# A change to a kernel

A Trainium2 kernel in raw Bass. Each change is traced through the code before it is run; then its result is given, and at the end why.

## The inputs

From the reference program:

~~~python
kernel_name = 'mk_conv_preact_d4_conv_nchw64_r2_c9aec5'
~~~

The reference program's inputs, by name, type and shape:

~~~text
x: float32 [4, 32, 96, 96]
L0_conv_w_qkv: float32 [96, 32]
L0_conv_rel_h: float32 [1, 14, 1, 4]
L0_conv_rel_w: float32 [1, 1, 14, 4]
L1_conv_W_ih: float32 [512, 32]
L1_conv_W_hh: float32 [512, 128]
L1_conv_b_ih: float32 [512]
L1_conv_b_hh: float32 [512]
L1_conv_W_lin: float32 [32, 128]
L1_conv_b_lin: float32 [32]
L2_conv_p_w: float32 [18, 32, 3, 3]
L2_conv_p_b: float32 [18]
L2_conv_m_w: float32 [9, 32, 3, 3]
L2_conv_m_b: float32 [9]
L2_conv_conv_w: float32 [32, 32, 3, 3]
L3_conv_M: float32 [8, 8]
~~~

## The kernel

This version passes the check below. Parts that the changes do not touch are left out, as marked.

~~~python
import itertools
from contextlib import ExitStack
import concourse.bass as bass
from concourse import mybir
F32 = mybir.dt.float32
BF16 = mybir.dt.bfloat16
I32 = mybir.dt.int32
U32 = mybir.dt.uint32
ALU = mybir.AluOpType
ACT = mybir.ActivationFunctionType
AX = mybir.AxisListType
P = 128
B, C, H, W = 4, 32, 96, 96
J = 4
R = H // J
HALO = 3
XR = R + 2 * HALO
GN_EPS = 1e-5
BLOCK = 8
WIN = BLOCK + 2 * HALO
HEADS = 4
D = C // HEADS
NB = 6
KEYS = WIN * WIN
HKEYS = KEYS // 2
HWIN = WIN // 2
QS = BLOCK * BLOCK
SCOLS = NB * BLOCK + 2 * HALO
NTERM = 6
ROWS = NTERM * 2 * D
NT = R // BLOCK
NG = 2 * NT
NU = NG * J
KR = 4
SLOTS = (3, 2, 2, 2)
PSLOTS = 4
K_TERMS = (slice(0, 3), slice(3, 5), slice(5, 6))
STORES = 6
HID = 128
CHUNKS = ((0, 8), (8, 24), (24, 48), (48, 96))
CHUNK = max(b - a for a, b in CHUNKS)
LIN = 8
GATE_OF = (1, 2, 0, 3)
BOTH_GATE_OF = (2, 0, 1, 3)
WARM = 4
HIST = 16
NTAP = 9
PADW = W + 2
NOFF = 2 * NTAP
NOUT = NOFF + NTAP
BLK = 32
NCOL = W // BLK
TROWS = R + 2
TABLE = TROWS * PADW * J
MROWS = 8
CH = MROWS * NCOL
OFFSET_ROWS = ((4, 8, 8, 4), (8, 8, 8), (8, 8, 8), (8, 8, 8))
CHUNK_OF = [(p, sum(rows[:m]), rows[m]) for p, rows in enumerate(OFFSET_ROWS) for m in range(len(rows))]
CHUNKS_UPTO = [sum(len(rows) for rows in OFFSET_ROWS[:p]) for p in range(B + 1)]
UNITS = R * NCOL
UNIT_AT = [(n, u) for n, (_, _, rows) in enumerate(CHUNK_OF) for u in range(rows * NCOL)]
GUNITS = NCOL
NGRP = UNITS // GUNITS
GN = GUNITS * BLK
ADDS = 2
NADD = NGRP // ADDS
SLOTS2 = 4
RING = 6
TURNS = [(r, r + 1) for r in range(1, R + 2, 2)] + [(0,)]
HIGH_ORDER = [i + 1 - 2 * (i % 2) for i in range(len(TURNS) - 2)] + [len(TURNS) - 2]
HIGH_AT = {i: n + 1 for n, i in enumerate(HIGH_ORDER)}
TSTORES = ((1, 4, 2, 2), (4, 9, 4, 6), (9, 17, 8, 10), (17, 24, 12, 12), (24, 26, 13, 13), (0, 1, 14, 13))
BS = 8
PAIR = 2 * BS
NPAIR = W // PAIR
FIRST = 4
HALVES = ((0, FIRST), (FIRST, NPAIR))
USES = ((("q", 0), ("o", 0), ("o", 1)), (("k", 0), ("k", 1)), (("v", 0), ("v", 1)), (("v", 2),))
def use_at(G, b, s):
    if s >= len(USES[b]):
        return None
    kind, i = USES[b][s]
    of = {"q": G + 2, "k": G + 2, "v": G + 1, "o": G - 1}[kind]
    return (kind, of, i) if 0 <= of < NG else None
def last_use(G, b, s):
    if s:
        return use_at(G, b, s - 1)
    return use_at(G, b - 1, 2) if b else None
def misc_order():
    order = []
# ... lines 91 to 95 left out
    for U in range(NU):
        for s in range(3):
            if s == 2 and U + 2 < NU:
                order.append(("max", U + 2, 0))
            if use_at(U // J, U % J, s):
                order.append(use_at(U // J, U % J, s))
    return order + [("o", NG - 1, 0), ("o", NG - 1, 1)]
MISC = misc_order()
NM = len(MISC)
MISC_NUMBER = {use: n for n, use in enumerate(MISC)}
def prep_points(p):
    return TABLE_POINTS + 2 * len(OFFSET_ROWS[p])
def due_parts():
    stages = [(6 + 3 * NU + W + prep_points(0), 0)]
    for p in range(1, B):
        stages += [(6 + 3 * NU, ATTENDED[p]), (W, STEPPED[p]), (prep_points(p), PREPARED[p])]
    stages += [(NT + 1, SHARED[0]), (NT + 1, SHARED[1]), (REST[0], SHARED[1] + REST[0]), (NT + 1, SHARED[2]),
               (REST[1] - FLUSH, B * UNITS), (FLUSH, B * UNITS)]
    due, done = [], 0
    for n, upto in stages:
        due += [PARTS * done + PARTS * (upto - done) * (i + 1) // n for i in range(n)]
        done = upto
    return due
def first_point(due, units):
    return next(i for i, n in enumerate(due) if n >= PARTS * units)
def convolution_points(due):
    convolve_at, add_at = [], []
    for k in range(B * NGRP):
        at = first_point(due, GUNITS * (k + 1)) + 2
        if k % ADDS == 0 and k:
            at = max(at, add_at[-1] + 1)
        convolve_at.append(at)
        if k % ADDS == ADDS - 1:
            add_at.append(at + 2)
    return convolve_at, add_at
PARTS = 3
TABLE_POINTS = 4
FLUSH = 8
ATTENDED = (0, 28, 95, 167)
STEPPED = (0, 59, 127, 199)
PREPARED = (0, 66, 138, 210)
SHARED = (213, 216, 230)
REST = (10, 58 + FLUSH)
DUE = due_parts()
CONVOLVE_AT, ADD_AT = convolution_points(DUE)
def network(nc, x_in, l0, l1, l2, l3, out):
# ... lines 142 to 145 left out
    tables = [nc.dram_tensor(f"sample_table{p}", [TABLE, 4 * C], F32, kind="Internal").ap() for p in range(B)]
    k_parts = nc.dram_tensor("k_parts", [2, P, NTERM, NB * KEYS], BF16, kind="Internal").ap()
    q_parts = nc.dram_tensor("q_parts", [2, P, NTERM, NB * 2 * QS], BF16, kind="Internal").ap()
    x_parts = nc.dram_tensor("x_parts", [P, 3, W, R], BF16, kind="Internal").ap()
    ctx = ExitStack()
    with ctx:
        def sb(name, shape, dt=F32, where=ctx):
            return where.enter_context(nc.sbuf_tensor(name, shape, dt))
        def sem(name):
            return ctx.enter_context(nc.semaphore(name))
# ... lines 156 to 194 left out
        with ExitStack() as a0:
            strip = sb("strip", [P, 2, WIN, SCOLS], where=a0)
            xwin = sb("xwin", [P, NB, KEYS], where=a0)
            k32 = sb("k32", [P, NB, KEYS], where=a0)
            kp = sb("kp", [P, 3, NB, KEYS], BF16, where=a0)
            q32 = sb("q32", [P, NB, 2, QS], where=a0)
            qp = sb("qp", [P, 3, NB, 2, QS], BF16, where=a0)
            kst = sb("kst", [P, KR, 2, NB, KEYS], BF16, where=a0)
            qst = sb("qst", [P, KR, 2, NB, 2, QS], BF16, where=a0)
            v = sb("v", [HKEYS, 2, NB * 2, J, HEADS, D + 1], where=a0)
            pt = sb("pt", [HKEYS, PSLOTS, 2, 2, 2 * QS], where=a0)
            mx = sb("mx", [P, 2, 2, NB], where=a0)
            mparts = sb("mparts", [2 * NB, 2, 2, P], BF16, where=a0)
# ... lines 208 to 212 left out
            part = sb("part", [P, 3, CHUNK, R], BF16, where=a1)
            sig = sb("sig", [HID, 3, W], where=a1)
            gc = sb("gc", [HID, 2, W], where=a1)
            prod = sb("prod", [HID, 2, W], where=a1)
            tcell = sb("tcell", [HID, W], where=a1)
            hist = sb("hist", [HID, HIST, W], where=a1)
            ones = sb("ones", [96, 2 * W], BF16, where=a1)
            whh = sb("whh", [HID, 4 * HID], where=a1)
            wlin = sb("wlin", [HID, C], where=a1)
        with ExitStack() as a2:
            near = sb("near", [P, TROWS + 1, PADW + 1], where=a2)
            tab = sb("tab", [PADW, TROWS, J, 4 * C], where=a2)
            base = sb("base", [P, UNITS, NOFF], where=a2)
            cw = sb("cw", [P, NTAP, J * BLK], where=a2)
            ot = sb("ot", [P, CH * BLK], where=a2)
            raw = sb("raw", [P, CH, BLK], where=a2)
            pos = sb("pos", [P, CH, NOFF], where=a2)
            posi = sb("posi", [P, CH, NOFF], I32, where=a2)
            flo = sb("flo", [P, CH, NOFF], where=a2)
            gt = sb("gt", [P, CH, NOFF], where=a2)
            frac = sb("frac", [P, CH, NOFF], where=a2)
            rest = sb("rest", [P, CH, NOFF], where=a2)
            mask = sb("mask", [P, CH, NTAP], where=a2)
            mx0 = sb("mx0", [P, CH, NTAP], where=a2)
            mx1 = sb("mx1", [P, CH, NTAP], where=a2)
        with ExitStack() as a3:
            xr = sb("xr", [P, 2, NPAIR, P], where=a3)
            xt = sb("xt", [P, 2, NPAIR, P], where=a3)
        bank0 = ctx.enter_context(nc.psum_tensor("bank0", [P, 512], F32))
        gates_all = ctx.enter_context(nc.psum_tensor("gates", [P, 2048], F32))
        last = [ctx.enter_context(nc.psum_tensor(f"bank{i}", [P, 512], F32)) for i in range(5, 8)]
        bank = [bank0[:, :]] + [gates_all[:, 512 * i:512 * (i + 1)] for i in range(4)] + [b[:, :] for b in last]
        out_ps = [bank[0][:, ADDS * GN * i:ADDS * GN * (i + 1)] for i in range(2)]
        mean_ps = bank[0][:, 2 * ADDS * GN:2 * ADDS * GN + 1]
        var_ps = bank[0][:, 2 * ADDS * GN + 1:2 * ADDS * GN + 2]
        s_ps = bank[1:3]
        st_ps = bank[3:6]
        pv_ps = bank[6]
        misc_ps = bank[7]
        last_ps = (bank[7], bank[1])
        gate = [bank[1 + n][:, 0:2 * W] for n in range(4)]
        warm_ps = bank[7][:, 0:2 * W]
        weight_ps = bank[5][:, 0:GUNITS * NTAP * 4]
        sum_ps = bank[5][:, GUNITS * NTAP * 4:GUNITS * NTAP * 4 + NTAP * C].rearrange("p (n c) -> p n c", c=C)
        lin_ps = [bank[5 if p == 0 else 7][:, 0:LIN * R] for p in range(B)]
        turn_ps = bank[1:5]
        off_ps = bank[6:8]
        t_ps = bank[1:3]
        o_ps = bank[3:5]
        x_loaded = [[sem(f"x_loaded{p}{i}") for i in range(3)] for p in range(B)]
        quart_in = sem("quart_in")
        consts_in = sem("consts_in")
        later_in = sem("later_in")
        temps_in = sem("temps_in")
        pool_step = sem("pool_step")
        weights_ready = sem("weights_ready")
        fills_set = sem("fills_set")
        pool_passed = sem("pool_passed")
        pv_zero = sem("pv_zero")
        stats_done = sem("stats_done")
        gn_aggr = sem("gn_aggr")
        gn_mean = sem("gn_mean")
        gn_step = sem("gn_step")
        gn_dev = sem("gn_dev")
        gn_var = sem("gn_var")
        gn_std = sem("gn_std")
        gn_ready = sem("gn_ready")
        edges_zero = sem("edges_zero")
        pads_mean = sem("pads_mean")
        ones_set = sem("ones_set")
        ones_in = sem("ones_in")
        strip_ready = sem("strip_ready")
        win_ready = sem("win_ready")
        misc_done = sem("misc_done")
        k32_ready = sem("k32_ready")
        k_cast = sem("k_cast")
        k_rest = sem("k_rest")
        k_split = sem("k_split")
        q32_ready = sem("q32_ready")
        q_cast = sem("q_cast")
        q_rest = sem("q_rest")
        q_split = sem("q_split")
        v_ready = sem("v_ready")
        parts_stored = [sem(f"parts_stored{i}") for i in range(2)]
# ... lines 297 to 363 left out
        MATH = 21
        FIRST_CONSTS = 7
        LATER_CONSTS = 7
        TEMPS = 6
        def wait(eng, s, value):
            if value > 0:
                eng.wait_ge(s, value)
        def windows_of(strip_rows):
            (part, parts), (row, rows), (col, _) = strip_rows.ap
            return bass.AP(strip_rows.tensor, strip_rows.offset, [[part, parts], [BLOCK * col, NB], [row, rows], [col, WIN]])
        def image(p):
            return x[:, p, HALO:HALO + R, :]
        block = ctx.enter_context(nc.Block())
        @block.sync
        def _(sp):
            def load_x(p):
                for i in range(3):
                    rows = slice((0, 11, 19)[i], (11, 19, XR)[i])
                    sp.dma_start(x[:, p, rows, :], x_in[p, :, rows, :]).then_inc(x_loaded[p][i], 16)
            def store_k(p, G, i):
                GG = NG * p + G
                sp.wait_ge(*((k_cast, 2 * GG + i + 1) if i < 2 else (k_split, GG + 1)))
                terms = K_TERMS[i]
                sp.dma_start(k_parts[G % 2, :, terms, :],
                             kp[:, i].rearrange("p b n -> p (b n)").unsqueeze(1).to_broadcast(
                                 [P, terms.stop - terms.start, NB * KEYS])).then_inc(parts_stored[G % 2], 16)
            def store_q(p, G):
                sp.wait_ge(q_split, NG * p + G + 1)
                for terms in K_TERMS:
                    sp.dma_start(q_parts[G % 2, :, terms, :],
                                 qp[:, 0:terms.stop - terms.start].rearrange("p i b s q -> p i (b s q)")).then_inc(parts_stored[G % 2], 16)
            def stacks_free(p, G):
                for j in range(KR):
                    wait(sp, stacked[j], 32 * (NG * p + G - 1))
            def load_stack(p, U):
                G, j = U // J, U % J
                sp.wait_ge(parts_stored[G % 2], 16 * STORES * (NG // 2 * p + G // 2 + 1))
                wait(sp, st_done, NB * (NU * p + U - KR + 1))
                for stack, parts in ((kst[0:ROWS, j].rearrange("p a k n -> p a (k n)"), k_parts),
                                     (qst[0:ROWS, j].rearrange("p a k s q -> p a (k s q)"), q_parts)):
                    sp.dma_start(stack, parts[G % 2, C * j:C * (j + 1)].rearrange("(g r) t n -> (r t) g n", r=2 * D)).then_inc(
                        stacked[j], 16)
            def place_maxima(p, U):
                sp.wait_ge(m_split, 2 * (NU * p + U + 1))
                for i in range(2):
                    sp.dma_start(qst[ROWS + i:ROWS + i + 1, U % KR], mparts[0:2 * NB, U % 2, i, :]).then_inc(m_placed[U % KR], 16)
# ... lines 410 to 436 left out
            def sequence_parts(p):
                sp.wait_ge(x_added, 2 * NG * (p + 1))
                for dst, src in ((whh[:, :], w_hh), (wlin[:, :], w_lin)):
                    sp.dma_start(dst, src).then_inc(steps_in, 16)
                for k, (first, last) in enumerate(CHUNKS):
                    n = len(CHUNKS) * p + k
                    sp.wait_ge(part_ready, n + 1)
                    sp.dma_start(x_parts[:, :, first:last, :], part[:, :, 0:last - first, :]).then_inc(parts_out, 16)
                    sp.wait_ge(parts_out, 16 * (n + 1))
                    for row, piece in enumerate((0, 1, 2, 0)):
                        sp.dma_start(xs[C * row:C * (row + 1), :, first:last, :].rearrange("c j t f -> c j (t f)"),
                                     x_parts[:, piece, first:last, :].rearrange("(j c) t f -> c j (t f)", j=J)).then_inc(xs_in[k], 16)
            def prepare(p):
                sp.wait_ge(lin_added, W // LIN * (p + 1))
                wait(sp, tab_stored, 16 * len(TSTORES) * p)
                sp.dma_start(base[:, :, :].rearrange("p u n -> p (u n)"), pix_base).then_inc(base_in, 16)
                sp.dma_start(cw[:, :, :].rearrange("p t o -> p (t o)"), conv_w).then_inc(taps_in, 16)
                sp.dma_start(x[C:P, p, HALO - 1, :], x[0:P - C, p, HALO + R - 1, :]).then_inc(halo_in, 16)
                sp.dma_start(x[0:P - C, p, HALO + R, :], x[C:P, p, HALO, :]).then_inc(halo_in, 16)
                rows_of = tables[p].rearrange("(s r j) k -> s r (j k)", s=PADW, j=J)
                for a, b, low, high in TSTORES:
                    sp.wait_ge(tab_low, len(TURNS) * p + low)
                    sp.wait_ge(tab_high, (len(TURNS) - 1) * p + high)
                    sp.dma_start(rows_of[:, a:b, :], tab[:, a:b].rearrange("s r j k -> s r (j k)")).then_inc(tab_stored, 16)
            def store_rows(p):
                for r in range(NT):
                    sp.wait_ge(row_added, 2 * (NT * p + r + 1))
                    sp.dma_start(out[p, :, BS * r:BS * (r + 1), :], image(p)[:, BS * r:BS * (r + 1), :]).then_inc(out_stored, 16)
# ... lines 465 to 482 left out
        def _(pool):
            n = 0
            def then(ins):
                nonlocal n
                ins.then_inc(pool_step, 1)
                n += 1
                pool.wait_ge(pool_step, n)
            pool.memset(eps[:, :], GN_EPS).then_inc(fills_set, 1)
            pool.wait_ge(temps_in, 16 * TEMPS)
            pool.wait_ge(q_split, 2)
            then(pool.tensor_copy(wb[:, :], wih))
            then(pool.tensor_tensor(wih, wih, wb[:, :], ALU.subtract))
            then(pool.tensor_copy(wa[0:96, :], wb[0:96, :]))
            then(pool.tensor_copy(wb[:, :], wih))
            then(pool.tensor_copy(wa[96:128, :], wb[96:128, :]))
            then(pool.tensor_tensor(wih, wih, wb[:, :], ALU.subtract))
            then(pool.tensor_copy(wb[0:32, :], wih[0:32, :]))
            then(pool.memset(wb[96:128, :], 0.0))
            then(pool.tensor_tensor(bias_a[0:96], bias_a[0:96], bias_b[0:96], ALU.add))
            then(pool.tensor_copy(bw[0:96, :], bias_a[0:96]))
            then(pool.tensor_tensor(bias_a[0:96], bias_a[0:96], bw[0:96, :], ALU.subtract))
            then(pool.tensor_copy(bw[32:64, :], bias_a[32:64]))
            then(pool.tensor_copy(bw[64:96, :], bias_a[64:96]))
            then(pool.tensor_tensor(bias_a[64:96], bias_a[64:96], bw[64:96, :], ALU.subtract))
            then(pool.tensor_copy(bw[64:96, :], bias_a[64:96]))
            then(pool.tensor_tensor(kron[:, :], ml, mr, ALU.mult))
# ... lines 509 to 525 left out
        def _(act):
# ... lines 527 to 533 left out
            def normalise():
                nonlocal gn_count
                act.wait_ge(gn_var, gn_count + 1)
                act.activation(std[:, :], var_ps, ACT.Sqrt, bias=eps[:, :]).then_inc(gn_std, 1)
                gn_count += 1
                act.wait_ge(gn_ready, gn_count)
            def attention(p):
                def windows(G):
                    act.wait_ge(strip_ready, NG * p + G + 1)
                    if G > 0:
                        act.wait_ge(misc_done, NM * p + MISC_NUMBER["v", G - 1, 2] + 1)
                    elif p > 0:
                        act.wait_ge(misc_done, NM * (p - 1) + MISC_NUMBER["v", NG - 1, 2] + 1)
                    act.activation(xwin[:, :, :].rearrange("p b (i j) -> p b i j", j=WIN), windows_of(strip[:, G % 2]),
                                   ACT.Copy).then_inc(win_ready, 1)
                def read_q(G):
                    GG = NG * p + G
                    act.wait_ge(misc_done, NM * p + MISC_NUMBER["q", G, 0] + 1)
                    wait(act, q_split, GG)
                    for slot in range(2):
                        act.activation(q32[:, :, slot, :].rearrange("p k (i j) -> p k i j", j=BLOCK),
                                       misc_ps[:, 0:NB * QS].rearrange("p (i k j) -> p k i j", k=NB, j=BLOCK),
                                       ACT.Copy, scale=hmask[:, slot:slot + 1]).then_inc(q32_ready, 1)
                def cast_q(G, i):
                    GG = NG * p + G
                    if i == 0:
                        wait(act, parts_stored[(GG - 1) % 2], 16 * STORES * ((GG - 1) // 2 + 1))
                        act.wait_ge(q32_ready, 2 * GG + 2)
                    else:
                        act.wait_ge(q_rest, GG + 1)
                    act.activation(qp[:, i], q32[:, :, :, :], ACT.Copy).then_inc(q_cast, 1)
                def cast_k(G, i):
                    GG = NG * p + G
                    if i == 0:
                        wait(act, parts_stored[(GG - 1) % 2], 16 * STORES * ((GG - 1) // 2 + 1))
                        act.wait_ge(k32_ready, 2 * GG + 2)
                    else:
                        act.wait_ge(k_rest, GG + 1)
                    act.activation(kp[:, i], k32[:, :, :], ACT.Copy).then_inc(k_cast, 1)
                def read_v(G, i):
                    act.wait_ge(misc_done, NM * p + MISC_NUMBER["v", G, i] + 1)
                    if NG * p + G >= 2:
                        act.wait_ge(pv_done, NB * (NU * p + J * (G - 1)))
                    act.activation(v[:, G % 2, 4 * i:4 * i + 4, :, :, 0:D].rearrange("p t b h d -> p t (b h) d"),
                                   misc_ps[0:HKEYS, :].rearrange("p (t m d) -> p t m d", t=4, d=D), ACT.Copy).then_inc(v_ready, 1)
                def read_o(G, i):
                    GG = NG * p + G
                    act.wait_ge(misc_done, NM * p + MISC_NUMBER["o", G, i] + 1)
                    wait(act, x_added, 2 * (GG - 1) + i + 1)
                    rows = last_ps[i] if G == NG - 1 else misc_ps
                    act.activation(sums_in[:, i].rearrange("p k n -> p (k n)"), rows[:, 0:NB * QS], ACT.Copy).then_inc(sums_in_done, 1)
                def exps(U, blk):
                    n = NB * (NU * p + U) + blk
                    act.wait_ge(st_done, n + 1)
                    wait(act, pv_done, n - PSLOTS + 1)
                    act.activation(pt[:, n % PSLOTS].rearrange("p a c n -> p (a c n)"), st_ps[n % SLOTS[p]][0:HKEYS, :],
                                   ACT.Exp).then_inc(exp_done, 1)
# ... lines 591 to 609 left out
                for U in range(NU):
                    G, b = U // J, U % J
                    for s in range(3):
                        exps(U, 2 * s)
                        exps(U, 2 * s + 1)
                        use = last_use(G, b, s)
                        if use and use[0] == "q":
                            read_q(use[1])
                        if use and use[0] == "o":
                            read_o(use[1], use[2])
                        if use and use[0] == "v":
                            read_v(use[1], use[2])
                        if (b, s) == (0, 0) and G + 1 < NG:
                            windows(G + 1)
# ... lines 624 to 634 left out
            def lstm(p):
                def cast_part(k, i):
                    n = len(CHUNKS) * p + k
                    T = CHUNKS[k][1] - CHUNKS[k][0]
                    if i == 0:
                        act.wait_ge(y_ready, n + 1)
                    else:
                        act.wait_ge(y_rest, n + 1)
                    act.activation(part[:, i, 0:T], xn[:, 0:T], ACT.Copy).then_inc(part_cast, 1)
# ... lines 644 to 649 left out
                for t in range(W):
                    tt = W * p + t
                    h, late = W * (t % 2), W * ((t + 1) % 2)
                    if p == 0:
# ... lines 654 to 660 left out
                        act.activation(sig[:, 2, :], gate[3][:, late:late + W], ACT.Sigmoid).then_inc(o_act, 1)
                    else:
                        act.wait_ge(g_done, tt + 1)
                        act.activation(gc[:, 0, :], gate[0][:, h:h + W], ACT.Tanh)
# ... lines 665 to 674 left out
            def prepare(p):
                def near_rows(a, b):
                    act.activation(near[:, a:b, 1:1 + W], x[:, p, HALO - 1 + a:HALO - 1 + b, :], ACT.Identity,
                                   bias=shift[:, p % 2, 2:3], scale=rstd[:, p % 2, 2:3]).then_inc(near_ready, 1)
                def low(i):
                    rows = [r for r in TURNS[i] if r < TROWS]
                    if i % 2 == 0 or i not in HIGH_AT:
                        act.wait_ge(tab_turned, len(TURNS) * p + i + 1)
                    else:
                        act.wait_ge(tab_high, (len(TURNS) - 1) * p + HIGH_AT[i])
                    act.activation(tab[:, rows[0]:rows[-1] + 1, :, 0:2 * C],
                                   turn_ps[i % 4][0:PADW, 0:2 * P * len(rows)].rearrange("p (r j k) -> p r j k", j=J, k=2 * C),
                                   ACT.Copy).then_inc(tab_low, 1)
                def offsets(n):
                    wait(act, raw_done, n)
                    cols = CHUNK_OF[n][2] * NCOL * BLK // 2
                    for half in range(2):
                        act.wait_ge(off_done, 2 * n + half + 1)
                        act.activation(ot[:, cols * half:cols * (half + 1)], off_ps[half][:, 0:cols], ACT.Identity,
                                       bias=obias[:, 0:1]).then_inc(off_out, 1)
                def masks(n):
                    N = CHUNK_OF[n][2] * NCOL
                    act.wait_ge(raw_done, n + 1)
                    wait(act, chain, MATH * n)
                    act.activation(mask[:, 0:N, :], raw[:, 0:N, NOFF:NOUT], ACT.Sigmoid).then_inc(mask_done, 1)
# ... lines 700 to 714 left out
                def normed(r):
                    n = NT * p + r
                    wait(act, row_turned, n - 1)
                    rows = x[:, p, HALO + BS * r:HALO + BS * (r + 1), :].rearrange("p h (c w) -> p c h w", w=PAIR)
                    act.activation(xr[:, r % 2].rearrange("p c (h w) -> p c h w", w=PAIR), rows, ACT.Identity,
                                   bias=shift[:, p % 2, 3:4], scale=rstd[:, p % 2, 3:4]).then_inc(row_normed, 1)
                def evacuate(r):
                    n = NT * p + r
                    act.wait_ge(row_turned, n + 1)
                    wait(act, row_multiplied, n - 1)
                    for i, (a, b) in enumerate(HALVES):
                        act.activation(xt[:, r % 2, a:b, :], t_ps[i][:, 0:P * (b - a)].rearrange("p (c n) -> p c n", n=P),
                                       ACT.Copy).then_inc(turned_out, 1)
# ... lines 728 to 740 left out
        def _(dve):
# ... lines 742 to 746 left out
            def combine(p, kind, records):
# ... lines 748 to 750 left out
                dve.wait_ge(stats_done, records_made)
                of = conv_stats[:, p, 0:6 * records] if kind == 3 else stats[:, par, kind, 0:6 * records]
                dve.bn_aggr(mv[:, :], of).then_inc(gn_aggr, 1)
                dve.wait_ge(gn_mean, i + 1)
                dve.tensor_copy(mean[:, par, kind:kind + 1], mean_ps).then_inc(gn_step, 1)
                dve.wait_ge(gn_step, 3 * i + 1)
                dve.tensor_tensor(dev[:, :], mv[:, 0:1], mean[:, par, kind:kind + 1], ALU.subtract).then_inc(gn_step, 1)
                dve.wait_ge(gn_step, 3 * i + 2)
                dve.scalar_tensor_tensor(out=var[:, :], in0=dev[:, :], scalar=dev[:, 0:1], in1=mv[:, 1:2],
# ... lines 760 to 767 left out
            def record(p, kind, k, pixels):
                nonlocal records_made
                to = conv_stats[:, p, 6 * k:6 * k + 6] if kind == 3 else stats[:, p % 2, kind, 6 * k:6 * k + 6]
                dve.bn_stats(to, pixels).then_inc(stats_done, 1)
                records_made += 1
            def weigh(uu):
                slot, (chunk, at) = uu % RING, UNIT_AT[uu]
                if uu % GUNITS == 0:
                    wait(dve, weighted, 2 * uu)
                    dve.tensor_copy(weight_ps, weight[:, chunk % SLOTS2, at:at + GUNITS].rearrange("p u n k -> p (u n k)")).then_inc(
                        weights_placed, 1)
                dve.wait_ge(gathered[slot], 16 * NTAP * (uu // RING + 1))
                dve.wait_ge(weights_placed, uu // GUNITS + 1)
                col = NTAP * 4 * (uu % GUNITS)
                w = weight_ps[:, col:col + NTAP * 4].rearrange("p (n k) -> p n k", k=4)
                corners = got[:, slot, :, 0:3 * C].rearrange("p n (k c) -> p n k c", c=C)
# ... lines 784 to 786 left out
            def add_corners(uu):
                slot = uu % RING
                dve.wait_ge(weighted, 2 * uu + 2)
                dve.tensor_tensor(sum_ps, sum_ps, got[:, slot, :, 2 * C:3 * C], ALU.add).then_inc(corners_added, 1)
                dve.wait_ge(corners_added, 2 * uu + 1)
                dve.tensor_tensor(sum_ps, sum_ps, got[:, slot, :, C:2 * C], ALU.add).then_inc(corners_added, 1)
            def turn(uu):
                k, i = uu // GUNITS, uu % GUNITS
                dve.wait_ge(corners_added, 2 * uu + 2)
                wait(dve, samp_turned, uu)
                dve.tensor_tensor(samp[:, :, :], sum_ps, got[:, uu % RING, :, 0:C], ALU.add).then_inc(reduced, 1)
                dve.wait_ge(reduced, uu + 1)
                if i == 0:
                    wait(dve, convolved, k - 1)
                dve.transpose(turned[:, k % 2, :, BLK * i:BLK * (i + 1)], samp[:, :, :]).then_inc(samp_turned, 1)
            def add_rows(n):
                p, k = n // NADD, n % NADD
                dve.wait_ge(convolved, ADDS * (n + 1))
                rows = image(p)[:, ADDS * k:ADDS * (k + 1), :].rearrange("p h w -> p (h w)")
                dve.tensor_tensor(rows, out_ps[n % 2], rows, ALU.add).then_inc(rows_added, 1)
                dve.wait_ge(rows_added, n + 1)
                record(p, 3, k, rows)
            def point():
                nonlocal point_count, parts_done, adds_done
                i = point_count
                point_count += 1
                while parts_done < DUE[i]:
                    if parts_done % PARTS == 0:
                        weigh(parts_done // PARTS)
                    elif parts_done % PARTS == 1:
                        add_corners(parts_done // PARTS)
                    else:
                        turn(parts_done // PARTS)
                    parts_done += 1
                while adds_done < B * NADD and ADD_AT[adds_done] <= i:
                    add_rows(adds_done)
                    adds_done += 1
            def points(n):
                for i in range(n):
                    point()
            def attention(p):
                def load_strip(G):
                    GG = NG * p + G
                    if GG >= 2:
                        of_p, of_G = (p, G - 2) if G >= 2 else (p - 1, NG + G - 2)
                        dve.wait_ge(win_ready, GG - 1)
                        dve.wait_ge(misc_done, NM * of_p + MISC_NUMBER["q", of_G, 0] + 1)
                        dve.wait_ge(misc_done, NM * of_p + MISC_NUMBER["k", of_G, 1] + 1)
                    to, of = (slice(HALO, SCOLS), slice(0, SCOLS - HALO)) if G % 2 == 0 else \
                             (slice(0, SCOLS - HALO), slice(W - (SCOLS - HALO), W))
                    t = G // 2
                    dve.tensor_scalar(strip[:, G % 2, :, to], x[:, p, BLOCK * t:BLOCK * t + WIN, of], rstd[:, p % 2, 0:1],
                                      shift[:, p % 2, 0:1], ALU.mult, ALU.add).then_inc(strip_ready, 1)
                def read_k(G, i):
                    GG = NG * p + G
                    dve.wait_ge(misc_done, NM * p + MISC_NUMBER["k", G, i] + 1)
                    if i == 0:
                        wait(dve, k_split, GG)
                    half = slice(HKEYS * i, HKEYS * (i + 1))
                    dve.tensor_tensor(k32[:, :, half].rearrange("p b (i j) -> p b i j", j=WIN),
                                      windows_of(misc_ps[:, 0:HWIN * SCOLS].rearrange("p (i j) -> p i j", j=SCOLS)),
                                      relb[:, half].rearrange("p (i j) -> p i j", j=WIN).unsqueeze(1).to_broadcast([P, NB, HWIN, WIN]),
                                      ALU.add).then_inc(k32_ready, 1)
                def rest_k(G):
                    GG = NG * p + G
                    dve.wait_ge(k_cast, 2 * GG + 1)
                    dve.tensor_tensor(k32[:, :, :], k32[:, :, :], kp[:, 0], ALU.subtract).then_inc(k_rest, 1)
                def split_k(G):
                    GG = NG * p + G
                    dve.wait_ge(k_cast, 2 * GG + 2)
                    dve.tensor_tensor(kp[:, 2], k32[:, :, :], kp[:, 1], ALU.subtract).then_inc(k_split, 1)
                def rest_q(G):
                    GG = NG * p + G
                    dve.wait_ge(q_cast, 2 * GG + 1)
                    dve.tensor_tensor(q32[:, :, :, :], q32[:, :, :, :], qp[:, 0], ALU.subtract).then_inc(q_rest, 1)
                def split_q(G):
                    GG = NG * p + G
                    dve.wait_ge(q_cast, 2 * GG + 2)
                    dve.tensor_tensor(qp[:, 2], q32[:, :, :, :], qp[:, 1], ALU.subtract).then_inc(q_split, 1)
                def row_max(U, j):
                    f = NB * (NU * p + U) + j
                    dve.wait_ge(s_filled, f + 1)
                    dve.tensor_reduce(mx[:, U % 2, j // 3, 2 * (j % 3):2 * (j % 3) + 2],
                                      s_ps[j % 2][:, 0:2 * KEYS].rearrange("p (k n) -> p k n", n=KEYS), AX.X, ALU.max).then_inc(s_read, 1)
                def split_max(U):
                    UU = NU * p + U
                    dve.wait_ge(misc_done, NM * p + MISC_NUMBER["max", U, 0] + 1)
                    if UU >= 2:
                        dve.wait_ge(m_placed[(U - 2) % KR], 32 * ((UU - 2) // KR + 1))
                    src = misc_ps[0:2 * NB, 0:P]
                    dve.tensor_scalar(mparts[:, U % 2, 0, :], src, -1.0, None, ALU.mult).then_inc(m_split, 1)
                    dve.wait_ge(m_split, 2 * UU + 1)
                    dve.scalar_tensor_tensor(out=mparts[:, U % 2, 1, :], in0=src, scalar=-1.0, in1=mparts[:, U % 2, 0, :],
                                             op0=ALU.mult, op1=ALU.subtract).then_inc(m_split, 1)
                def read_sums(U):
                    UU = NU * p + U
                    dve.wait_ge(pv_done, NB * (UU + 1))
                    if U >= J:
                        dve.wait_ge(misc_done, NM * p + MISC_NUMBER["o", U // J - 1, 1] + 1)
                    elif p > 0:
                        dve.wait_ge(misc_done, NM * (p - 1) + MISC_NUMBER["o", NG - 1, 1] + 1)
                    dve.tensor_copy(osb[:, U % J, :], pv_ps[:, 0:NB * QS]).then_inc(pv_read, 1)
                def add_attention(G, i):
                    n = 2 * (NG * p + G) + i
                    dve.wait_ge(sums_in_done, n + 1)
                    dve.reciprocal(sums_in[:, i, 1, :], sums_in[:, i, 1, :]).then_inc(recip_done, 1)
                    dve.wait_ge(recip_done, n + 1)
                    dve.tensor_tensor(sums_in[:, i, 0, :], sums_in[:, i, 0, :], sums_in[:, i, 1, :], ALU.mult).then_inc(quot_done, 1)
                    dve.wait_ge(quot_done, n + 1)
                    top = BLOCK * (G // 2)
                    rows = image(p)[:, top:top + BLOCK, NB * BLOCK * (G % 2):NB * BLOCK * (G % 2 + 1)].rearrange(
                        "p i (t b j) -> p t b i j", b=2, j=BLOCK)[:, :, i]
                    dve.tensor_tensor(rows, sums_in[:, i, 0, :].rearrange("p (t i j) -> p t i j", i=BLOCK, j=BLOCK), rows,
                                      ALU.add).then_inc(x_added, 1)
                    if G % 2 == 1 and i == 1:
                        dve.wait_ge(x_added, n + 1)
                        for k in range(2):
                            half = top + BLOCK // 2 * k
# ... lines 905 to 949 left out
                for U in range(NU):
                    G, b = U // J, U % J
                    for s in range(3):
                        use = last_use(G, b, s)
                        if use and use[0] == "k":
                            read_k(use[1], use[2])
                        ahead = U + 2 + s // 2
                        if ahead < NU:
# ... lines 958 to 981 left out
            def lstm(p):
                def columns(k):
                    first, last = CHUNKS[k]
                    n = len(CHUNKS) * p + k
                    if k >= 1:
                        dve.wait_ge(parts_out, 16 * n)
                    dve.tensor_scalar(xn[:, 0:last - first], image(p).rearrange("p f t -> p t f")[:, first:last, :],
                                      mean[:, p % 2, 1:2], rstd[:, p % 2, 1:2], ALU.subtract, ALU.mult).then_inc(y_ready, 1)
                def rest_part(k):
                    T = CHUNKS[k][1] - CHUNKS[k][0]
                    dve.wait_ge(part_cast, 2 * (len(CHUNKS) * p + k) + 1)
                    dve.tensor_tensor(xn[:, 0:T], xn[:, 0:T], part[:, 0, 0:T], ALU.subtract).then_inc(y_rest, 1)
                def last_part(k):
                    T = CHUNKS[k][1] - CHUNKS[k][0]
                    dve.wait_ge(part_cast, 2 * (len(CHUNKS) * p + k) + 2)
                    dve.tensor_tensor(part[:, 2, 0:T], xn[:, 0:T], part[:, 1, 0:T], ALU.subtract).then_inc(part_ready, 1)
                def add_linear(g):
                    n = W // LIN * p + g
                    dve.wait_ge(lin_done, n + 1)
                    cols = image(p)[:, :, LIN * g:LIN * (g + 1)]
                    dve.scalar_tensor_tensor(out=cols, in0=lin_ps[p].rearrange("p (t f) -> p f t", f=R), scalar=blin[:, 0:1],
                                             in1=cols, op0=ALU.add, op1=ALU.add).then_inc(lin_added, 1)
                    if g % 2 == 1:
                        dve.wait_ge(lin_added, n + 1)
                        k = g // 2
                        record(p, 2, k, image(p)[:, :, 2 * LIN * k:2 * LIN * (k + 1)])
# ... lines 1008 to 1017 left out
                for t in range(W):
                    tt = W * p + t
                    if p == 0:
# ... lines 1021 to 1025 left out
                        dve.wait_ge(prods_done, 2 * (tt + 1))
                    else:
                        dve.wait_ge(if_act, tt - W + 1)
                        dve.tensor_tensor(prod[:, :, :].rearrange("p k n -> p (k n)"), sig[:, 0:2].rearrange("p k n -> p (k n)"),
# ... lines 1030 to 1046 left out
            def prepare(p):
                def high(i):
                    rows = [r for r in TURNS[i] if r >= 1]
                    if i % 2 == 0:
                        dve.wait_ge(tab_low, len(TURNS) * p + i + 1)
                    else:
                        dve.wait_ge(tab_turned, len(TURNS) * p + i + 1)
                    dve.tensor_copy(tab[:, rows[0] - 1:rows[-1], :, 2 * C:4 * C],
                                    turn_ps[i % 4][0:PADW, 0:2 * P * len(rows)].rearrange("p (r j k) -> p r j k", j=J, k=2 * C)).then_inc(
                                        tab_high, 1)
# ... lines 1057 to 1073 left out
            def pixel_math(n):
                p, first, N = CHUNK_OF[n][0], NCOL * CHUNK_OF[n][1], NCOL * CHUNK_OF[n][2]
                k = n * MATH
                assert n < SLOTS2 or parts_done // PARTS >= sum(NCOL * rows for _, _, rows in CHUNK_OF[:n - SLOTS2 + 1])
                def then(ins):
                    nonlocal k
                    ins.then_inc(chain, 1)
                    k += 1
                    dve.wait_ge(chain, k)
# ... lines 1083 to 1095 left out
                then(dve.tensor_tensor(gt[:, 0:N, :], flo[:, 0:N, :], pos[:, 0:N, :], ALU.is_gt))
                then(dve.tensor_tensor(flo[:, 0:N, :], flo[:, 0:N, :], gt[:, 0:N, :], ALU.subtract))
                then(dve.tensor_tensor(frac[:, 0:N, :], pos[:, 0:N, :], flo[:, 0:N, :], ALU.subtract))
                then(dve.tensor_scalar(rest[:, 0:N, :], frac[:, 0:N, :], -1.0, 1.0, ALU.mult, ALU.add))
                then(dve.tensor_scalar(part_of, rows, float(R), None, ALU.is_ge))
# ... lines 1101 to 1116 left out
                def add(r):
                    n = NT * p + r
                    dve.wait_ge(row_multiplied, n + 1)
                    for i, (a, b) in enumerate(HALVES):
                        rows = image(p)[:, BS * r:BS * (r + 1), PAIR * a:PAIR * b].rearrange("p h (c w) -> p c h w", w=PAIR)
                        dve.wait_ge(row_normed, n + 1)
                        dve.tensor_tensor(rows, o_ps[i][:, 0:P * (b - a)].rearrange("p (c h w) -> p c h w", h=BS, w=PAIR), rows,
                                          ALU.add).then_inc(row_added, 1)
# ... lines 1125 to 1142 left out
        def _(pe):
# ... lines 1144 to 1146 left out
            def combine():
                nonlocal gn_count
                i = gn_count
                pe.wait_ge(gn_aggr, i + 1)
                pe.matmul(mean_ps, quart[:, :], mv[:, 0:1], start=True, stop=True).then_inc(gn_mean, 1)
                pe.wait_ge(gn_dev, i + 1)
                pe.matmul(var_ps, quart[:, :], var[:, :], start=True, stop=True).then_inc(gn_var, 1)
                gn_count += 1
            def convolve(k):
                n = k // ADDS
                pe.wait_ge(samp_turned, GUNITS * (k + 1))
                if k % ADDS == 0:
                    wait(pe, rows_added, n)
                at = GN * (k % ADDS)
                for tap in range(NTAP):
                    mm = pe.matmul(out_ps[n % 2][:, at:at + GN], wout[:, tap, :], turned[:, k % 2, tap, :], start=(tap == 0), stop=(tap == NTAP - 1))
                mm.then_inc(convolved, 1)
            def point():
                nonlocal point_count, groups_done
                i = point_count
                point_count += 1
                while groups_done < B * NGRP and CONVOLVE_AT[groups_done] <= i:
                    convolve(groups_done)
                    groups_done += 1
            def points(n):
                for i in range(n):
                    point()
            def attention(p):
# ... lines 1175 to 1189 left out
                def out_rows(to, i, columns):
                    N = BLOCK * NB * BLOCK // 2
                    for k in range(2):
                        for slot in range(2):
                            for j in columns:
                                mm = pe.matmul(to[C * j:C * (j + 1), N * k:N * (k + 1)], hrows[:, i, k, slot, :],
                                               osb[:, j, :].rearrange("p (t s q) -> p s t q", s=2, q=QS)[:, slot],
                                               start=(slot == 0), stop=(slot == 1))
                    return mm
                def project(kind, G, i):
                    GG = NG * p + G
# ... lines 1201 to 1220 left out
                def maxima(U):
                    misc_free(MISC_NUMBER["max", U, 0])
                    pe.wait_ge(s_read, NB * (NU * p + U + 1))
                    pe.transpose(misc_ps[0:2 * NB, 0:P], mx[:, U % 2].rearrange("p a k -> p (a k)"), ident[:, :]).then_inc(misc_done, 1)
                def fill(U, j):
                    UU = NU * p + U
                    if j == 0:
                        pe.wait_ge(stacked[U % KR], 32 * (UU // KR + 1))
                    f = NB * UU + j
                    wait(pe, s_read, f - 1)
                    for k in range(2):
                        blk = 2 * (j % 3) + k
                        mm = pe.matmul(s_ps[j % 2][:, KEYS * k:KEYS * (k + 1)],
                                       qst[0:ROWS, U % KR, j // 3, blk].rearrange("p s q -> p (s q)"),
                                       kst[0:ROWS, U % KR, j // 3, blk, :], start=True, stop=True)
                    mm.then_inc(s_filled, 1)
                def turned_scores(U, blk):
                    UU = NU * p + U
# ... lines 1239 to 1249 left out
                def sums(U, s):
                    UU = NU * p + U
# ... lines 1252 to 1336 left out
                def both_recurrence(t):
                    pe.wait_ge(hid_done, W * p + t)
                    h = W * (t % 2)
                    for n, g in enumerate(BOTH_GATE_OF):
                        mm = pe.matmul(gate[n][:, h:h + W], whh[:, HID * g:HID * (g + 1)], hist[:, (t - 1) % HIST, :], start=False, stop=True,
                                       skip_group_check=True)
                        if n != 1:
                            mm.then_inc((g_done, None, if_done, o_done)[n], 1)
# ... lines 1345 to 1358 left out
                def inputs_ahead(t):
                    if t + 1 == W:
                        return
                    if t % 2 == 1:
                        pe.wait_ge(g_act, W * p + t + 1)
                        inputs(t + 1, t + 3, (0, 1))
                    else:
                        pe.wait_ge(o_act, W * p + t + 1)
                        inputs(t + 1, min(t + 3, W), (2, 3))
                def recurrence(t):
                    pe.wait_ge(hid_done, W * p + t)
                    for n in range(4):
                        h = W * ((t + n // 2) % 2)
                        pe.matmul(gate[n][:, h:h + W], whh[:, HID * GATE_OF[n]:HID * (GATE_OF[n] + 1)], hist[:, (t - 1) % HIST, :],
                                  start=False, stop=True, skip_group_check=True).then_inc((f_done, g_done, i_done, o_done)[n], 1)
                def keep_warm():
                    for i in range(WARM):
                        pe.matmul(warm_ps, wa[:, HID * (i % 4):HID * (i % 4 + 1)], xs[:, :, 0:2, :].rearrange("p j t f -> p t j f"),
                                  start=True, stop=True)
                def linear(g):
                    wait(pe, lin_added, W // LIN * p + g)
                    at = LIN * g % HIST
                    for j in range(J):
                        mm = pe.matmul(lin_ps[p][C * j:C * (j + 1), :], wlin[:, :], hist[:, at:at + LIN, R * j:R * (j + 1)], start=True, stop=True)
                    mm.then_inc(lin_done, 1)
# ... lines 1384 to 1413 left out
            def prepare(p):
                def turn(i):
                    pe.wait_ge(near_ready, 5 * p + min(i // 4 + 1, 3) if i < 12 else 5 * p + i - 8)
                    if i >= 4:
                        pe.wait_ge(tab_low, len(TURNS) * p + i - 3)
                        pe.wait_ge(tab_high, (len(TURNS) - 1) * p + HIGH_AT[i - 4])
                    for n, r in enumerate(TURNS[i]):
                        dst = turn_ps[i % 4][0:PADW, 2 * P * n:2 * P * (n + 1)].rearrange("p (j s c) -> p s j c", j=J, c=C)
                        for s in range(2):
                            mm = pe.transpose(dst[:, s], near[:, r, s:s + PADW], ident[:, :])
                    mm.then_inc(tab_turned, 1)
                def offsets(n):
                    _, first, rows = CHUNK_OF[n]
                    if first == 0:
                        pe.wait_ge(taps_in, 16 * (p + 1))
                    for half in range(2):
                        wait(pe, off_out, 2 * (n - 1) + half + 1)
                        for tap in range(NTAP):
                            top = first + rows // 2 * half + tap // 3
                            mm = pe.matmul(off_ps[half][:, 0:rows // 2 * W], cw[:, tap, :],
                                           near[:, top:top + rows // 2, tap % 3:tap % 3 + W], start=(tap == 0), stop=(tap == NTAP - 1))
                        mm.then_inc(off_done, 1)
                        point()
# ... lines 1437 to 1447 left out
                def turn(r):
                    n = NT * p + r
                    pe.wait_ge(row_normed, n + 1)
                    wait(pe, turned_out, 2 * n)
                    for c in range(NPAIR):
                        i = c // FIRST
                        mm = pe.transpose(t_ps[i][:, P * (c - FIRST * i):P * (c - FIRST * i + 1)], xr[:, r % 2, c, :], ident[:, :])
                    mm.then_inc(row_turned, 1)
                def multiply(r):
                    n = NT * p + r
                    pe.wait_ge(turned_out, 2 * n + 2)
                    wait(pe, row_added, 2 * n)
                    for c in range(NPAIR):
                        i = c // FIRST
                        mm = pe.matmul(o_ps[i][:, P * (c - FIRST * i):P * (c - FIRST * i + 1)], xt[:, r % 2, c, :], kron[:, :],
                                       start=True, stop=True)
                    mm.then_inc(row_multiplied, 1)
# ... lines 1465 to 1486 left out
def kernel(**inputs):
# ... lines 1488 to 1493 left out
    def put(name, array):
        array = np.ascontiguousarray(array)
        arrays[name] = array
        return nc.dram_tensor(name, array.shape, mybir.dt.from_np(array.dtype), kind="ExternalInput").ap()
    def diagonal(w):
        w = np.asarray(w)
        full = np.zeros((J, C) + w.shape[1:-1] + (J, w.shape[-1]), np.float32)
        for j in range(J):
            full[j, :, ..., j, :] = w
        return full.reshape(P, -1)
# ... lines 1504 to 1516 left out
    ones_rows = nc.dram_tensor("ones_rows", [2, KR * 2 * NB * KEYS], BF16, kind="ExternalInput").ap()
    arrays["ones_rows"] = np.ones((2, KR * 2 * NB * KEYS), mybir.dt.np(BF16))
    l0 = [put("w_q", diagonal(w_qkv[0:C].T)), put("w_k", diagonal(w_qkv[C:2 * C].T)), put("w_v", diagonal(w_qkv[2 * C:3 * C].T)),
          put("rel", np.tile(rel, (P // D, 1))), put("head_mask", head_mask),
          put("head_rows", head_rows.reshape(P, 8 * C)), ones_rows]
    def bias_rows(b):
        rows = np.zeros((96, 4 * HID), np.float32)
        rows[0] = rows[32] = rows[64] = b
        return rows
    l1 = [put("w_ih", np.tile(a["L1_conv_W_ih"].T, (4, 1))), put("w_hh", a["L1_conv_W_hh"].T),
          put("b_ih", bias_rows(a["L1_conv_b_ih"])), put("b_hh", bias_rows(a["L1_conv_b_hh"])),
          put("w_lin", a["L1_conv_W_lin"].T), put("b_lin", np.tile(a["L1_conv_b_lin"], J)[:, None])]
# ... lines 1529 to 1547 left out
    out = nc.dram_tensor("out", [B, P, R, W], F32, kind="ExternalOutput").ap()
# ... lines 1549 to 1552 left out
~~~

## The check

Each version is built for the chip and then run in the instruction-level simulator with its race detector on. The run must end, and the outputs must be finite and agree with the reference within bounds. A version can fail by a data race, a semaphore race, a deadlock, NaN or inf, wrong values, a read of memory that it has not written, or a refusal by the build. The simulator fills memory that was never written with NaN and refuses most reads of bytes that still belong to an earlier tile.

## Change 1, to the kernel above

~~~diff
--- before.py
+++ after.py
@@ -249,6 +249,7 @@
         st_ps = bank[3:6]
         pv_ps = bank[6]
         misc_ps = bank[7]
+        pause_ps = bank[5][:, GUNITS * NTAP * 4 + NTAP * C:GUNITS * NTAP * 4 + NTAP * C + 4 * NB * 4].rearrange("p (u b n) -> p u b n", u=4, b=NB)
         last_ps = (bank[7], bank[1])
         gate = [bank[1 + n][:, 0:2 * W] for n in range(4)]
         warm_ps = bank[7][:, 0:2 * W]
@@ -847,22 +848,42 @@
                                       windows_of(misc_ps[:, 0:HWIN * SCOLS].rearrange("p (i j) -> p i j", j=SCOLS)),
                                       relb[:, half].rearrange("p (i j) -> p i j", j=WIN).unsqueeze(1).to_broadcast([P, NB, HWIN, WIN]),
                                       ALU.add).then_inc(k32_ready, 1)
+                def pieces(p, n):
+                    return (slice(0, n),) if p == 0 else [slice(i, i + 1) for i in range(n)]
+                def pause(use, b):
+                    dve.memset(pause_ps[:, use, b.start], 0.0)
                 def rest_k(G):
                     GG = NG * p + G
                     dve.wait_ge(k_cast, 2 * GG + 1)
-                    dve.tensor_tensor(k32[:, :, :], k32[:, :, :], kp[:, 0], ALU.subtract).then_inc(k_rest, 1)
+                    for b in pieces(p, NB):
+                        if b.start:
+                            pause(0, b)
+                        ins = dve.tensor_tensor(k32[:, b, :], k32[:, b, :], kp[:, 0, b], ALU.subtract)
+                    ins.then_inc(k_rest, 1)
                 def split_k(G):
                     GG = NG * p + G
                     dve.wait_ge(k_cast, 2 * GG + 2)
-                    dve.tensor_tensor(kp[:, 2], k32[:, :, :], kp[:, 1], ALU.subtract).then_inc(k_split, 1)
+                    for b in pieces(p, NB):
+                        if b.start:
+                            pause(1, b)
+                        ins = dve.tensor_tensor(kp[:, 2, b], k32[:, b, :], kp[:, 1, b], ALU.subtract)
+                    ins.then_inc(k_split, 1)
                 def rest_q(G):
                     GG = NG * p + G
                     dve.wait_ge(q_cast, 2 * GG + 1)
-                    dve.tensor_tensor(q32[:, :, :, :], q32[:, :, :, :], qp[:, 0], ALU.subtract).then_inc(q_rest, 1)
+                    for b in pieces(p, NB):
+                        if b.start:
+                            pause(2, b)
+                        ins = dve.tensor_tensor(q32[:, b, :, :], q32[:, b, :, :], qp[:, 0, b], ALU.subtract)
+                    ins.then_inc(q_rest, 1)
                 def split_q(G):
                     GG = NG * p + G
                     dve.wait_ge(q_cast, 2 * GG + 2)
-                    dve.tensor_tensor(qp[:, 2], q32[:, :, :, :], qp[:, 1], ALU.subtract).then_inc(q_split, 1)
+                    for b in pieces(p, NB):
+                        if b.start:
+                            pause(3, b)
+                        ins = dve.tensor_tensor(qp[:, 2, b], q32[:, b, :, :], qp[:, 1, b], ALU.subtract)
+                    ins.then_inc(q_split, 1)
                 def row_max(U, j):
                     f = NB * (NU * p + U) + j
                     dve.wait_ge(s_filled, f + 1)
~~~

### Trace

**Step 1. Hunks.**
- `pause_ps` is a new fp32 view of `bank[5]`, after `weight_ps` and `sum_ps`, shaped `p u b n`.
- `pieces(p, n)` gives one slice for p = 0 and six one-block slices otherwise. `pause(use, b)` is a DVE memset of `pause_ps[:, use, b.start]`.
- `rest_k` is split over `b`. It touches `k32` and `kp[:, 0]`, and `k_rest` is incremented by the last piece.
- `split_k` is split likewise: `kp[:, 2]`, `k32`, `kp[:, 1]`, `k_split`.
- `rest_q` and `split_q` are split the same way: `q32`, `qp`, `q_rest`, `q_split`.

**Step 2. Columns of the view.** R = 96 // 4 = 24, NCOL = 3 and GUNITS = 3. `weight_ps` takes 3·9·4 = 108 columns, 0..107. `sum_ps` takes 9·32 = 288, columns 108..395. The view takes 4·6·4 = 96, columns 396..491, inside 512. With u = 4 and b = 6, n = 96/24 = 4, so the rearrange divides. `bank[5]` is `b[:, :]`, already an AP. Use 0, block 1 lands on 400..403; use 3, block 5 on 488..491, the last ones. No two (use, block) pairs overlap, and none touches the weights or sums.

**Step 3. Legality of the memset.** The output is fp32 in PSUM, [128, 4]. The Trainium skill's PSUM page lets VectorE write 4-byte dtypes there. It also says such a write leaves `has_written` alone, so no accumulation group changes state.

**Step 4. Does another engine use bank 5 when a pause runs?** The uses of bank 5 are `st_ps = bank[3:6]`, `lin_ps[0]`, `weight_ps` and `sum_ps`. The pause runs only for p ≥ 1, since `pieces(0, 6)` is `(slice(0, 6),)` with start 0.
- Scores: `exps` reads `st_ps[n % SLOTS[p]]`. SLOTS is (3, 2, 2, 2), so for p ≥ 1 only banks 3 and 4 are read. The writer `turned_scores` is partly left out, but it must fill what `exps` reads.
- Linear: `lin_ps` picks bank 5 only for p = 0 and bank 7 afterwards. The p = 0 matmuls write columns 0..191, and DVE waits `lin_done` up to n + 1 = 12 in `add_linear(11)` before batch 1.
- The p = 0 reads of slot 2 by ACT precede the p = 0 sums that DVE takes after `pv_done` in `read_sums`.
- `turn_ps` is banks 1 to 4, gates are banks 1 to 4, `off_ps` is 6 and 7, `t_ps` and `o_ps` are 1 to 4.

`point` also calls `weigh` from batch 1's attention onwards, because the first stage in `due_parts` goes up to 0 units. It copies into `weight_ps` of bank 5 from DVE with no wait on PE printed for that bank. Bank 5 is thus DVE's own in this phase, by the printed uses. `project` and `inputs` are partly left out and are not judged.

**Step 5. Shapes of the pieces.** `k32` is [P, 6, 196], since WIN = 14. `k32[:, b, :]` is [P, 1, 196], and `kp[:, 0, b]` from [P, 3, 6, 196] is [P, 1, 196]. `q32[:, b, :, :]` is [P, 1, 2, 64], and `qp[:, 2, b]` is [P, 1, 2, 64]. All match. For p = 0 the slice covers 0..5 and the operands equal the old ones. For p = 1 the union of blocks 0, 1, ..., 5 is the whole.

**Step 6. Semaphore counts.** `ins` is the last piece, and each function increments once. For p = 1, G = 0, GG = 6: `rest_k` waits `k_cast` ≥ 13 and raises `k_rest` to 7. ACT's `cast_k(G, 1)` waits `k_rest` ≥ 7. `split_k` waits `k_cast` ≥ 14 and raises `k_split` to 7, which `store_k` with i = 2 waits for. At GG = 23 the values are `k_cast` 47 and 48, and `k_rest` and `k_split` 24. The q side has the same counts. No deadlock arises.

**Step 7. Do pieces 0..4, which have no increment, finish before ACT reads them?** ACT's second cast reads all of `k32` and is released by piece 5. Issue order alone would not prove this. The Trainium skill's PSUM page calls VectorE a strict FIFO and says that an engine-attached update fires on instruction completion. Its Vector page says that a next op that is held does not start until the pipe empties, and that one that is not held starts earlier, yet warns that this is not a visibility fence for an immediately following same-engine read. That warning concerns reading a preceding op's result with no semaphore. Here the reader is ACT, behind a completion semaphore of a later instruction, with at least one whole op after each earlier piece. The printed `gc[:, 0, :]` Tanh on ACT is likewise written without an increment of its own.

**Step 8. Does any piece read what its predecessor wrote?** Piece b reads `k32` block b and `kp[:, 0]` block b, and writes `k32` block b. Piece b + 1 touches block b + 1 only. The in-place overlap is exact, as before. `split_k` reads `k32` after `k_cast` ≥ 2·GG + 2, which follows `k_rest`. No piece reads an unfenced result.

**Step 9. Repeated writes of the pause columns.** `pause(0, 1)` at G and at G + 1 write the same columns. Between them stands the last piece's `k_rest`, then ACT's second cast, then the later `k_cast` wait on DVE. For use 1, `k_split` leads to `store_k`, then `parts_stored`, then ACT's first cast, whose `k_cast` the next call waits for. The q uses follow `q_rest` and `q_split` the same way. Within one call all blocks differ. Nothing reads these columns, so NaN or stale data cannot flow from them.

**Step 10. Free waits for the outputs.** `kp[:, 2]` is written after `k_cast` 2·GG + 2, itself after ACT waited for the previous group's `parts_stored`. The split leaves that unchanged. `qp[:, 2]` rests on the same wait in `cast_q`.

**Step 11. Neighbours on DVE.** All SBUF inputs start at partition 0, so the two-input quadrant hang cannot arise. Subtraction per block gives the same values. SBUF does not grow.

**Step 12. Forecast.** No fault was found. The riskiest new access is the memset into bank 5 beside PE and ACT scores. It is closed by `SLOTS = (3, 2, 2, 2)` together with `bank[5 if p == 0 else 7]`, which keep bank 5 for DVE when p ≥ 1. The remaining doubt is how the race detector credits the unmarked pieces. A pass is expected.

Verdict before the run: it passes the check (chance of passing: 90 in 100).

### Result

The version passed the check. It also gave the right result on a Trainium2 chip.

## Why change 1 passed

A near version failed with a data race:

~~~text
PsumBankConflict: PSUM bank conflict (core 0): DVE WRITE(bank6) and the earlier PE WRITE(bank6) both use PSUM bank 6, partitions 0-31, and nothing orders them: the earlier instruction is PE instruction #3771 and engine DVE is only synchronized with PE instructions through #3758.
Prior Instruction I-32758 :  PE Matmult out=[dt.float32@bank6_set+128:[[512, 18], [1, 128]]] in=[dt.float32@pt_set+128:[[2048, 98], [1, 128]], dt.float32@v_set+756:[[3456, 98], [1, 18]]] start_tensor_calc=False stop_tensor_calc=True tile_size=(128, 32) tile_position=(0, 0) 
Current Instruction I-18124 : DVE Memset out=[dt.float32@bank6_set+449:[[512, 128], [1, 5]]] mode=Const constant=0 
~~~

From that version to this one:

~~~diff
--- before.py
+++ after.py
@@ -250,5 +250,5 @@
         pv_ps = bank[6]
         misc_ps = bank[7]
-        pause_ps = bank[6][:, NB * QS:NB * QS + 4 * NB * 5].rearrange("p (u b n) -> p u b n", u=4, b=NB)
+        pause_ps = bank[5][:, GUNITS * NTAP * 4 + NTAP * C:GUNITS * NTAP * 4 + NTAP * C + 4 * NB * 4].rearrange("p (u b n) -> p u b n", u=4, b=NB)
         last_ps = (bank[7], bank[1])
         gate = [bank[1 + n][:, 0:2 * W] for n in range(4)]
~~~

The easiest break is the new DVE memset sharing a PSUM bank with another engine. `pause` runs only when `b.start` is nonzero, so only for p ≥ 1. There `SLOTS = (3, 2, 2, 2)` keeps `st_ps` scores in banks 3 and 4, and `lin_ps` takes `bank[7]`. Bank 5 is then used in the printed code only by DVE's `weight_ps` and `sum_ps`, columns 0 to 395, while the pauses stay within columns 396 to 491.

The near version put the view in `bank[6]` from column `NB * QS` = 384. Its message names a DVE memset at column 449, which is 384 + 65: use 2, block 1, so `rest_q`. It met a PE matmul in bank 6 reading `pt` and `v`, the attention sums behind `pv_ps`. `rest_q` waits only for `k_cast`'s counterpart `q_cast`, which does not order it with those sums; the message says DVE was synchronized with PE only through #3758, against #3771. The columns were disjoint, but the rule, from the message and the PSUM skill page, goes by bank × quadrant. The line that prevents it here is the new `pause_ps = bank[5][...]`.

The unmarked pieces are covered by the last piece's increment on the in-order DVE queue; the pass agrees.

The trace in hindsight. The forecast was right. Step 4 decided it, by listing every printed user of bank 5 for p ≥ 1; step 2 kept the columns apart. Recounted: columns 396 to 491, `k_cast` 13 and 14 at GG = 6, 47 and 48 at GG = 23. Step 4 inferred the slots of `turned_scores`, partly left out, from `exps`, and set `project` and `inputs` aside; the run shows no conflict there. The doubt about how the race detector credits pieces without an increment is settled for the checker by the pass, and the right result on the chip was reported separately.

To carry over. When an engine gets a new PSUM write, even to unused columns, list every other engine's use of that whole bank in the same phase and find the wait or slot constant that keeps them apart.
